# A change to a kernel

A Trainium2 kernel in raw Bass. Each change is traced through the code before it is run; then its result is given, and at the end why.

## The inputs

The reference program's inputs, by name, type and shape:

~~~text
L0_attn_x: float32 [4, 2048, 512]
L0_attn_wq: float32 [512, 512]
L0_attn_wk: float32 [512, 512]
L0_attn_wv: float32 [512, 512]
L0_attn_wo: float32 [512, 512]
L0_ffn_Wq: float32 [512, 512]
L0_ffn_bq: float32 [512]
L0_ffn_Wk: float32 [512, 512]
L0_ffn_bk: float32 [512]
L0_ffn_Wv: float32 [512, 512]
L0_ffn_bv: float32 [512]
L0_ffn_Wp: float32 [512, 512]
L0_ffn_bp: float32 [512]
L0_ffn_Wr: float32 [15, 512]
L0_ffn_br: float32 [15]
L0_ffn_Ws: float32 [2, 512]
L0_ffn_bs: float32 [2]
L0_ffn_temperature: float32 [16, 1, 1]
L0_ffn_query_embedding: float32 [16, 1, 32]
~~~

## The kernel

This version passes the check below. Parts that the changes do not touch are left out, as marked.

~~~python
from contextlib import ExitStack
import concourse.bass as bass
from concourse import mybir
F32 = mybir.dt.float32
F16 = mybir.dt.float16
BF16 = mybir.dt.bfloat16
I32 = mybir.dt.int32
ALU = mybir.AluOpType
ACT = mybir.ActivationFunctionType
AX = mybir.AxisListType
P = 128
B, S, D, H, HD = 4, 2048, 512, 16, 32
HG = P // HD
NG = H // HG
KC = D // P
# ... lines 16 to 18 left out
BT = 4
BN = BT * P
NB = S // BN
QN = 512
NQ = S // QN
NBLK = NIG * NB
W6 = 6 * P
Q_, K_, V_, LQ_, LK_, LV_ = range(6)
NR, NS = 15, 2
NL = NR + NS
# ... lines 29 to 35 left out
XS = 2.0 ** 10
XN = 22.63
XC2 = (2 * XN) ** 2
KW = 2.0 ** 6
KS = 1.0 / (XS * KW)
CROW = 2.0 ** 15
# ... lines 42 to 44 left out
FIRST, LAST = -NB, NBLK
# ... lines 46 to 93 left out
    return sum(gate_block(i) is not None for i in range(FIRST, min(s, LAST)))
# ... lines 95 to 97 left out
for s_ in range(FIRST, LIGHT):
# ... lines 99 to 103 left out
for s_ in range(LIGHT, LAST):
# ... lines 105 to 113 left out
FIN_BUF, FIN_PREV, FIN_LOADS = [], [], []
for u_, (kind_, t_) in enumerate(USES):
# ... lines 116 to 131 left out
def build(nc, x_d, w6_d, wop_d, wg_d, bqkv_d, bp_d, bg_d, temp_d, qe_d, out_d):
# ... lines 133 to 140 left out
    with ExitStack() as ctx:
        def sem(name):
            return ctx.enter_context(nc.semaphore(name))
# ... lines 144 to 152 left out
        def sb(name, shape, dt=F32):
            off = cursor[0]
            cursor[0] += size(shape, dt)
            return at(name, shape, dt, off)
        ident, causal = sb("ident", [P, P]), sb("causal", [P, P])
        headmask, headmask_b = sb("headmask", [P, HG]), sb("headmask_b", [P, HG], BF16)
        ones = sb("ones", [P, P])
        blockden, ones_v = sb("blockden", [P, P]), sb("ones_v", [P, HD])
        crow_ones = sb("crow_ones", [P, BN], F16)
        crow = sb("crow", [P, P], F16)
        bp, bg = sb("bp", [P, D]), sb("bg", [P, NL])
        bcol = sb("bcol", [P, NG, 3])
        bqs, bvs, c2 = sb("bqs", [P, NG]), sb("bvs", [P, NG]), sb("c2", [P, NG])
        bkr = sb("bkr", [1, D])
        cq, fac = sb("cq", [P, H]), sb("fac", [P, H])
        lam, lamflag, inv_c, shift_c = (sb(n, [P, NG]) for n in ("lam", "lamflag", "inv_c", "shift_c"))
        s_w, s_v, u_w = sb("s_w", [P, 1]), sb("s_v", [P, 1]), sb("u_w", [P, 1])
        f_o, f_h, v1_one, den_one, eps1 = (sb(n, [P, 1]) for n in ("f_o", "f_h", "v1_one", "den_one", "eps1"))
        s_o, s_g, u_o, u_h, u_g = (sb(n, [P, 1]) for n in ("s_o", "s_g", "u_o", "u_h", "u_g"))
        wg_hi, wg_lo = sb("wg_hi", [P, KC, NL], F16), sb("wg_lo", [P, KC, NL], F16)
# ... lines 173 to 178 left out
        cmean, cshift = sb("cmean", [1, P]), sb("cshift", [1, P])
# ... lines 180 to 215 left out
        phqT, phkT = sb("phqT", [P, BN]), sb("phkT", [P, BN])
# ... lines 217 to 228 left out
        wop_raw = sb("wop_raw", [P, 2, KC, D])
        assert cursor[0] <= a2_
        cursor[0] = a2_
        w_raw = [None] + [sb(f"w_raw{g}", [P, KC, W6]) for g in range(1, NG)]
# ... lines 233 to 235 left out
        brow_b, et, esq, xsum = sb("brow_b", [P, NG, 3 * P]), sb("et", [P, H, HD]), sb("esq", [P, H, HD]), sb("xsum", [P, KC * P])
        wg_raw, ones_b, mats_g = sb("wg_raw", [P, KC, NL]), sb("ones_b", [P, P], BF16), sb("mats_g", [P, NG, 6])
        assert cursor[0] <= a1, (cursor[0], a1)
        cursor[0] = a3
        w_raw[0] = sb("w_raw0", [P, KC, W6])
        x_in += [sb(f"x_in{i}", [P, D]) for i in range(2, TT)]
        (temp, tnt, tsc, e2, tb, hk, a2, ra2, ratio, ratio_p, a0h, ra0, a_h, b_h, qa2, akrow, quarter) = (
            sb(n, [P, H]) for n in ("temp", "tnt", "tsc", "e2", "tb", "hk", "a2", "ra2", "ratio", "ratio_p", "a0h", "ra0",
                                    "a_h", "b_h", "qa2", "akrow", "quarter"))
        qa2m, lamr, mquarter = (sb(n, [P, NG]) for n in ("qa2m", "lamr", "mquarter"))
        mats, norm2, rnorm, t1, t2 = sb("mats", [P, 6]), sb("norm2", [P, 5]), sb("rnorm", [P, 5]), sb("t1", [P, 1]), sb("t2", [P, 1])
        assert cursor[0] <= nc.sbuf_usable_end, (cursor[0], nc.sbuf_usable_end)
        ps = ctx.enter_context(nc.psum_tensor("ps", [P, 8, 512], F32))
        bank = [ps[:, i, :] for i in range(8)]
        OUT = 4
        X1, X0, X2 = bank[5], bank[6], bank[7]
        const_in, wraw_in, wop_in = sem("const_in"), [sem(f"wraw_in{g}") for g in range(NG)], sem("wop_in")
        w_stored = sem("w_stored")
        x_first = [sem(f"x_first{i}") for i in range(TT // BT)]
        w_loaded = [sem(f"w_loaded{a}") for a in range(6)]
        xt_loaded, xt_stored, xb_loaded = ([sem(f"{n}{s}") for s in range(2)] for n in ("xt_loaded", "xt_stored", "xb_loaded"))
        y_loaded, y_stored = ([sem(f"{n}{s}") for s in range(2)] for n in ("y_loaded", "y_stored"))
        y_late = sem("y_late")
        fin_loaded = [sem(f"fin_loaded{s}") for s in range(NFIN_LATE)]
        o_stored, h_stored = sem("o_stored"), sem("h_stored")
        den_out, den_in, rden_out, rden_in, dl_out, dl_in, rdl_out, rdl_in, rq_out, rq_in = (
            sem(n) for n in ("den_out", "den_in", "rden_out", "rden_in", "dl_out", "dl_in", "rdl_out", "rdl_in", "rq_out", "rq_in"))
        settled, pool_const, dve_link, act_const, pool_pow = (
            sem(n) for n in ("settled", "pool_const", "dve_link", "act_const", "pool_pow"))
        temp_ready, ratio_ready, qa2_ready, norm2_ready, scales_ready, e2_ready = (
# ... lines 266 to 272 stand in the diff
        k_proj, khi_done, klo_done, ksq_done, kmax_mm, kmax_red = (
            sem(n) for n in ("k_proj", "khi_done", "klo_done", "ksq_done", "kmax_mm", "kmax_red"))
        q_proj, qb_done, ssq_mm, ss_kept, rn_done, rns_done, rq_mm, rq_kept, qs_done, qhi_done, qlo_done = (
            sem(n) for n in ("q_proj", "qb_done", "ssq_mm", "ss_kept", "rn_done", "rns_done", "rq_mm", "rq_kept", "qs_done",
                             "qhi_done", "qlo_done"))
        v_proj, v_kept = sem("v_proj"), sem("v_kept")
        kmx1_ready, bound_turned, flag_ready = (sem(n) for n in ("kmx1_ready", "bound_turned", "flag_ready"))
        ql_proj, kl_proj, ql_part, kl_part, phq_done, phk_done, phk_turned, pk_kept = (
            sem(n) for n in ("ql_proj", "kl_proj", "ql_part", "kl_part", "phq_done", "phk_done", "phk_turned", "pk_kept"))
        scan_done, pz_ready, dl_mm, dl_kept, rdl_done = (sem(n) for n in ("scan_done", "pz_ready", "dl_mm", "dl_kept", "rdl_done"))
        at_done, am_ready, kv_done, kv_kept, state_ready, num_done, num_kept, o1_ready, ohi_done, olo_done = (
            sem(n) for n in ("at_done", "am_ready", "kv_done", "kv_kept", "state_ready", "num_done", "num_kept", "o1_ready", "ohi_done",
                             "olo_done"))
        scan_staged, scan_scored, scan_max, scan_turned, scan_row, scan_dve = (
            sem(n) for n in ("scan_staged", "scan_scored", "scan_max", "scan_turned", "scan_row", "scan_dve"))
        scored, exped, weighted, summed, out_kept, den_done, den_kept, rden_done, hm_done, hhi_done, hlo_done = (
            sem(n) for n in ("scored", "exped", "weighted", "summed", "out_kept", "den_done", "den_kept", "rden_done", "hm_done",
                             "hhi_done", "hlo_done"))
        fin_used, lg_kept, gate_z, gate_exp, gain_ready, y_biased, yo_done, y_done = (
            sem(n) for n in ("fin_used", "lg_kept", "gate_z", "gate_exp", "gain_ready", "y_biased", "yo_done", "y_done"))
# ... lines 293 to 295 left out
        N_SPLITS = 6 * NG + KC
        def split_group(s):
# ... lines 298 to 304 stand in the diff
            return slice(h * HD, (h + 1) * HD)
        def cols128(j):
            return slice(j * P, (j + 1) * P)
        block = ctx.enter_context(nc.Block())
        @block.sync
        def _(sp):
# ... lines 311 to 316 left out
            for dst, src in (
                (bp[:], bp_d.partition_broadcast(P)),
                (bg[:], bg_d.partition_broadcast(P)),
                (temp[:], temp_d.partition_broadcast(P)),
                (et[:].rearrange("p h e -> p (h e)"), qe_d.partition_broadcast(P)),
                (wg_raw[:], wg_d),
                (brow_b[:].rearrange("p g n -> p (g n)"), bqkv_d.rearrange("g n -> (g n)").partition_broadcast(P)),
            ):
                sp.dma_start(dst, src).then_inc(const_in, 16)
            with nc.allow_non_contiguous_dma(reason="a few biases, once"):
# ... lines 327 to 335 stand in the diff
                sp.wait_ge(x_turned, t - 1 if t >= TT + 2 else t - TT + 1)
                sp.dma_start(x_in[t % 2][:], x_d[t // TT, token_rows(t), :]).then_inc(xt_loaded[t % 2], 16)
# ... lines 338 to 342 left out
            def load_block(n):
                first = (n // (NB * NG) * NB + n % NB) * BT
                for i in range(2):
                    sp.wait_ge(xt_stored[i], (first + BT) // 2 * 32)
                if n >= 2:
                    sp.wait_ge(ql_proj, n - 1)
                for tile, src in ((x_hi, xhi_d), (x_lo, xlo_d)):
                    sp.dma_start(tile[n % 2][:].rearrange("p t k n -> p t (k n)"),
                                 src[first:first + BT].rearrange("t p e -> p t e")).then_inc(xb_loaded[n % 2], 16)
# ... lines 352 to 355 left out
            def block_tiles(n):
                first = (n // (NB * NG) * NB + n % NB) * BT
# ... lines 358 to 373 left out
            def load_use(kind, t):
                u = USE_AT[kind, t]
                f = t // BT
                last = (f // NB * NG + NG - 1) * NB + f % NB
# ... lines 378 to 585 left out
            for t in range(L0, NT):
                add_bias(t)
# ... lines 588 to 597 stand in the diff
                    act.wait_ge(n2_done, g - 1)
                s_.activation(wsq[g % 2][:], w_raw[g][:], ACT.Square).then_inc(wsq_ready, 1)
            def square_wop(i):
                act.wait_ge(wop_in, 16)
# ... lines 602 to 604 left out
                for k in range(2):
                    ins = s_.activation(flat[:, k * 2 * D:(k + 1) * 2 * D].rearrange("p (a n) -> p a n", a=2),
                                        wop_raw[:, :, 2 * i + k, :], ACT.Square)
# ... lines 608 to 610 left out
            def split_w(g, a):
# ... lines 612 to 614 left out
                s_.activation((ws_hi if g else w_hi)[:, a], w_raw[g][:, :, a * P:(a + 1) * P], ACT.Copy, scale=s_w[:, 0:1]
                              ).then_inc(whi_split, 1)
            def split_wop(k):
                s_.activation(wop_hi[:, :, k, :], wop_raw[:, :, k, :], ACT.Copy, scale=s_o[:, 0:1]).then_inc(whi_split, 1)
            def keep_x(t, bk):
                act.wait_ge(x_turned, t + 1)
                if t >= 2:
                    act.wait_ge(xt_stored[t % 2], t // 2 * 32)
                    act.wait_ge(x_summed, min(t - 1, TT))
# ... lines 624 to 629 stand in the diff
                    square_wop(t - 10)
                if t == NORMS_AT + 1:
# ... lines 632 to 634 left out
            def keep_q(n):
# ... lines 636 to 638 left out
                s_.activation(sq[:], X1, ACT.Square, bias=bqs[:, g:g + 1], scale=1.0 / XS)
                act.wait_ge(qlo_done, n)
                s_.activation(qb[:], X1, ACT.Identity, bias=bqs[:, g:g + 1], scale=1.0 / XS).then_inc(qb_done, 1)
            def keep_ss(n):
                act.wait_ge(ssq_mm, n + 1)
                act.wait_ge(rn_done, n)
                s_.activation(ss[:], X2[:, 0:BT * HG], ACT.Copy).then_inc(ss_kept, 1)
            def keep_rq(n):
                act.wait_ge(rq_mm, n + 1)
                act.wait_ge(rq_out, n * 16)
# ... lines 649 to 654 stand in the diff
                act.wait_ge(k_proj, n + 1)
                s_.activation(k_hi[n // NB % 2][:, n % NB * BN:(n % NB + 1) * BN], X0, ACT.Copy, scale=KS).then_inc(khi_done, 1)
# ... lines 657 to 660 left out
            def keep_v(n, i):
                act.wait_ge(v_proj, 2 * n + i + 1)
                act.wait_ge(num_done, n)
                both = X2.rearrange("p (t a n) -> p t a n", t=2, a=2)
                first = n % NB * BT + 2 * i
                s_.activation(v[n // NB % 2][:, first:first + 2, :], both[:, :, 0, :], ACT.Copy)
                s_.activation(vl[:, 2 * i:2 * i + 2, :], both[:, :, 1, :], ACT.Copy).then_inc(v_kept, 1)
            def phi_parts(src, proj, part, used):
# ... lines 669 to 671 left out
                s_.activation(r1[:], src, ACT.Identity, bias=1.0, scale=u_w[:, 0:1]).then_inc(part, 1)
# ... lines 673 to 819 left out
        def _(pe):
            t_ = nc.tensor
            pe.wait_ge(pool_const, POOL_CONST)
            def norms(g):
# ... lines 824 to 826 left out
                for a in range(2):
                    for k in range(KC):
                        last = t_.matmul(bank[2 * (g % 2) + a][:, 0:3 * P], ones_b[:], wsq[g % 2][:, k, a * 3 * P:(a + 1) * 3 * P],
                                         start=(k == 0), stop=(k == KC - 1))
                last.then_inc(n2_done, 1)
            def norms_wop(i):
# ... lines 833 to 835 left out
                for k in range(2):
                    for a in range(2):
                        last = t_.matmul(bank[a], ones_b[:], flat[:, (2 * k + a) * D:(2 * k + a + 1) * D],
                                         start=(i == 0 and k == 0), stop=(i == 1 and k == 1))
                if i:
                    for k in range(KC):
                        last = t_.matmul(bank[OUT][:, 0:NL], ones_b[:], flat[:, 4 * D + k * NL:4 * D + (k + 1) * NL],
                                         start=(k == 0), stop=(k == KC - 1))
                last.then_inc(n2_done, 1)
            def turn_x(t, bk):
                pe.wait_ge(ln_done, t + 1)
                for k in range(KC):
                    last = t_.transpose(bk[:, cols128(k)], x_in[t if t < TT else t % 2][:, cols128(k)], ident[:])
                last.then_inc(x_turned, 1)
            for t in range(TT):
                if t >= 3:
                    pe.wait_ge(xlo_kept, t - 2)
                turn_x(t, (X0, X1, X2)[t % 3])
                if t in (3, 5, 7, 9):
# ... lines 855 to 867 stand in the diff
            def pairs(k):
                return ((w_hi, x_hi, k == 0), (w_hi, x_lo, False), (w_lo, x_hi, False))
            def project(dst, a, n, ks, close=True):
                for k in ks:
                    for w, x, first in pairs(k):
                        last = t_.matmul(dst, w[:, a, k, :], x[n % 2][:, :, k, :], start=first,
                                         stop=(close and k == KC - 1 and w is w_lo))
                return last
            def project_v(n, i):
                for j in range(2):
                    for k in range(KC):
                        for w, x, first in pairs(k):
                            last = t_.matmul(X2[:, j * 2 * P:(j + 1) * 2 * P], x[n % 2][:, 2 * i + j, k, :],
                                             w[:, V_::LV_ - V_, k, :], start=first, stop=(k == KC - 1 and w is w_lo))
                last.then_inc(v_proj, 1)
# ... lines 883 to 886 left out
            def total(m, bk=X2):
                pe.wait_ge(summed, (m + 1) * N_ADDS)
                for h in range(HG):
                    last = t_.matmul(bk[rows32(h), :], ones_v[:], acc[:, h, :], start=True, stop=True)
                last.then_inc(den_done, 1)
            def linear_den(n):
                pe.wait_ge(pz_ready, n + 1)
                t_.matmul(X1, blockden[:], zc[:], start=True, stop=True).then_inc(dl_mm, 1)
            def mean_k(g):
                pe.wait_ge(xbar_ready, g // NG + 1)
                weights_in(K_, g)
                for k in range(KC):
                    last = t_.matmul(X0[0:1, 0:P], xbar[:, k, :], w_hi[:, K_, k, :], start=(k == 0), stop=(k == KC - 1))
                last.then_inc(mean_done, 1)
            def sum_q(n):
                pe.wait_ge(qb_done, n + 1)
                for j in range(BT):
# ... lines 904 to 912 stand in the diff
                pe.wait_ge(pk_kept, p + 1)
                pe.wait_ge(v_kept, 2 * p + 2)
                for j in range(BT):
                    last = t_.matmul(X1[:, cols128(j)], pk[:, j, :], vl[:, j, :], start=True, stop=True)
                last.then_inc(kv_done, 1)
            def key(n):
                weights_in(K_, n // NB)
                pe.wait_ge(crow_ready, n // NB + 1)
                project(X0, K_, n, range(KC), close=False)
                t_.matmul(X0, crow[:], crow_ones[:], start=False, stop=True).then_inc(k_proj, 1)
            def numerators(p):
                for j in range(BT):
                    i = p * BT + j
                    pe.wait_ge(state_ready, i + 1)
                    t_.matmul(X1[:, cols128(j)], st[:, i % NST, :], phqT[:, cols128(j)], start=True, stop=True)
                    for h in range(HG):
                        last = t_.matmul(X1[rows32(h), cols128(j)], vl[:, j, rows32(h)], am[:, h, j, :], start=False, stop=True,
                                         skip_group_check=True)
                last.then_inc(num_done, 1)
            def turn_r(n):
# ... lines 933 to 938 stand in the diff
                pe.wait_ge(phk_done, n + 1)
                for j in range(BT):
                    last = t_.transpose(X1[:, cols128(j)], phkT[:, cols128(j)], ident[:])
                last.then_inc(phk_turned, 1)
            def branch(dst, use, a, ks=range(KC)):
# ... lines 944 to 946 left out
                for k in ks:
                    for i, w in ((0, wop_hi), (0, wop_lo), (1, wop_hi)):
                        last = t_.matmul(dst, operand[:, i, k, :], w[:, a, k, :], start=(k == 0 and i == 0 and w is wop_hi),
                                         stop=(k == KC - 1 and i == 1))
                if ks[-1] == KC - 1:
                    last.then_inc(fin_used, 1)
            def gates(f, bk):
                for j in range(BT):
                    u = USE_AT["g", f * BT + j]
                    pe.wait_ge(fin_loaded[FIN_BUF[u]], FIN_LOADS[u] * 16)
                    for k in range(KC):
                        for i, w in ((0, wg_hi), (0, wg_lo), (1, wg_hi)):
                            last = t_.matmul(bk[:, j * NL:(j + 1) * NL], fin[FIN_BUF[u]][:, i, k, :], w[:, k, :],
# ... lines 960 to 967 left out
            def score(m, kt, wide):
# ... lines 969 to 972 left out
                for kk, qq in ((kh, qh), (kh, ql), (kl, qh)):
                    for h in range(HG):
                        last = t_.matmul(bank[h], kk[rows32(h), cols128(kt)], qq[rows32(h), :], start=(kk is kh and qq is qh),
                                         stop=(kk is kl and not wide))
                if wide:
                    for h in range(HG):
                        last = t_.matmul(bank[h], mone[rows32(h), :], mrow[rows32(h), m % NB * QN:(m % NB + 1) * QN], start=False,
                                         stop=True)
                last.then_inc(scored, 1)
            def weigh(m, kt):
# ... lines 983 to 986 left out
                for h in range(HG):
                    last = t_.matmul(bank[OUT][rows32(h), :], v[m // NB % 2][:, kt, rows32(h)], prob[i % 3][:, h, :],
                                     start=(kt == 0), stop=(kt == TT - 1))
                last.then_inc(weighted, 1)
            def step(s, wide):
                n, p, mp, t = prepared(s), trailing(s), ended(s), norm_tile(s)
                for kt in range(TT):
# ... lines 994 to 1015 left out
                    if kt == 3 and p is not None:
                        pe.wait_ge(am_ready, 2 * p + 2)
# ... lines 1018 to 1026 left out
                    if kt == 5:
                        if n is not None:
                            pe.wait_ge(klo_done, n + 1)
                        if t is not None:
                            turn_x(t, X0)
                        if n is not None:
                            pe.wait_ge(qb_done, n + 1)
# ... lines 1034 to 1039 stand in the diff
                    if kt == 7 and n is not None:
                        pe.wait_ge(kmax_red, n + 1)
# ... lines 1042 to 1045 left out
                        project(X0, LK_, n, (0, 1))
                    if kt == 8 and n is not None:
                        project(X0, LK_, n, (2, 3)).then_inc(kl_proj, 1)
                        if n % NB == NB - 1:
                            pe.wait_ge(rq_kept, n + 1)
                            pe.wait_ge(kmx1_ready, n // NB + 1)
                            t_.transpose(X1[0:1, 0:HG], kmx1[:], ident[0:HG, 0:HG]).then_inc(bound_turned, 1)
# ... lines 1053 to 1098 left out
                    if kt == 14 and out_tile(s) is not None:
                        pe.wait_ge(kv_kept, n + 1)
# ... lines 1101 to 1107 stand in the diff
                            pe.wait_ge(y_done, out_tile(s) + 1)
                        linear_den(n)
# ... lines 1110 to 1112 left out
            for s in range(FIRST, 0):
# ... lines 1114 to 1136 left out
            for ig in range(NIG):
# ... lines 1138 to 1140 left out
                for h in range(HG):
                    with pe.Fori(0, TT) as r:
                        pe.wait_ge(scan_staged, ig * SCANS + h * TT + r + 2)
                        pe.wait_ge(scan_row, ig * SCANS + h * TT + r + 1)
                        for i in range(4):
                            keys = slice(i * 512, (i + 1) * 512)
                            kh, kl = k_hi[ig % 2], k_lo[ig % 2]
                            for kk, qi in ((kh, 0), (kh, 1), (kl, 0)):
                                last = t_.matmul(bank[i], scan_q[rows32(h), qi, :], kk[rows32(h), keys],
# ... lines 1150 to 1159 left out
        def _(dve):
# ... lines 1161 to 1171 left out
            def temps(i):
                if i == 0:
                    dve.wait_ge(const_in, N_CONST)
                    link(v_.tensor_scalar(tnt[:], temp[:], -1.0, None, ALU.mult))
                    v_.tensor_tensor(tnt[:], tnt[:], temp[:], ALU.min).then_inc(temp_ready, 1)
                elif i == 1:
                    dve.wait_ge(act_const, 1)
                    v_.tensor_scalar(tnt[:], tnt[:], 1.0, None, ALU.add).then_inc(temp_ready, 1)
                else:
                    dve.wait_ge(act_const, 2)
                    link(v_.scalar_tensor_tensor(tsc[:], temp[:], 0.0, tnt[:], ALU.max, ALU.add))
                    link(v_.tensor_scalar(tsc[:], tsc[:], HD ** -0.5, None, ALU.mult))
                    link(v_.tensor_tensor(et[:], et[:], tsc[:].unsqueeze(2).broadcast_to([P, H, HD]), ALU.mult))
                    link(v_.tensor_tensor(esq[:], et[:], et[:], ALU.mult))
                    link(v_.tensor_reduce(e2[:], esq[:], AX.X, ALU.add))
                    link(v_.tensor_tensor(tnt[:], tsc[:], tsc[:], ALU.mult))
                    link(v_.tensor_tensor(tb[:], e2[:], tnt[:], ALU.add))
                    link(v_.tensor_scalar(tb[:], tb[:], 2.0, TINY, ALU.mult, ALU.max))
# ... lines 1190 to 1208 left out
            def scale_wk(g):
                wk = w_raw[g][:, :, K_ * P:(K_ + 1) * P].rearrange("p k (h e) -> p k h e", h=HG)
                for k in range(KC):
                    ins = v_.tensor_tensor(wk[:, k], wk[:, k], akrow[:, g * HG:(g + 1) * HG].unsqueeze(2).broadcast_to([P, HG, HD]), ALU.mult)
                ins.then_inc(ak_ready, 1)
            def scales():
                dve.wait_ge(pool_pow, 1)
                link(v_.tensor_scalar(t1[:], rnorm[:, 0:1], 2.0 ** 15, None, ALU.mult))
                power_of_two(s_w[:], t1[:])
                link(v_.reciprocal(t1[:], s_w[:]))
                dve.wait_ge(pool_pow, 2)
                link(v_.tensor_scalar(a0h[:], ratio_p[:], 2.0 ** 9, None, ALU.mult))
                power_of_two(a0h[:], a0h[:])
# ... lines 1222 to 1224 left out
                lam_h = lam[:].unsqueeze(2).broadcast_to([P, NG, HG])
                link(v_.tensor_tensor(by_group(a_h), by_group(a0h), lam_h, ALU.mult))
# ... lines 1227 to 1232 stand in the diff
                dve.wait_ge(n2_done, NG + 2)
                v_.tensor_reduce(t2[:], bank[OUT][:, 0:NL], AX.X, ALU.max)
                link(v_.tensor_reduce(t1[:], ps[:, 0:2, :], AX.XY, ALU.max))
                v_.tensor_scalar(norm2[:, 3:4], t1[:], TINY, None, ALU.max)
                v_.tensor_scalar(norm2[:, 4:5], t2[:], TINY, None, ALU.max).then_inc(norm2_ready, 1)
            def split_w(g, a):
# ... lines 1239 to 1242 left out
                v_.scalar_tensor_tensor(lo[:, a], w_raw[g][:, :, a * P:(a + 1) * P], s_w[:, 0:1], hi[:, a], ALU.mult, ALU.subtract
                                        ).then_inc(wlo_split, 1)
            def split_wop(k):
                dve.wait_ge(whi_split, 6 * NG + k + 1)
                v_.scalar_tensor_tensor(wop_lo[:, :, k, :], wop_raw[:, :, k, :], s_o[:, 0:1], wop_hi[:, :, k, :], ALU.mult, ALU.subtract
                                        ).then_inc(wlo_split, 1)
            def x_of(t):
                return x_in[t if t < TT else t % 2]
            def tile_stats(t):
# ... lines 1252 to 1257 left out
                v_.tensor_scalar(rstd_in[:, t % 2:t % 2 + 1], mv[:, t % 2, 1:2], LN_EPS, XS ** -2, ALU.add, ALU.mult).then_inc(ln_stat, 1)
            def normalise(t):
                dve.wait_ge(ln_pow, t + 1)
                v_.tensor_scalar(x_of(t)[:], x_of(t)[:], mv[:, t % 2, 0:1], rstd[:, t % 2:t % 2 + 1], ALU.subtract, ALU.mult).then_inc(ln_done, 1)
            def keep_x(t, bk):
# ... lines 1263 to 1265 left out
                v_.tensor_tensor(xt_lo[t % 2][:].rearrange("p k n -> p (k n)"), bk, xt_hi[t % 2][:].rearrange("p k n -> p (k n)"), ALU.subtract
                                 ).then_inc(xlo_kept, 1)
            def sum_x(t):
                link(v_.tensor_reduce(xpart[:, :, t % TT], xt_hi[t % 2][:], AX.X, ALU.add))
                if t % TT == TT - 1:
# ... lines 1271 to 1282 stand in the diff
                if 1 <= i <= TT:
# ... lines 1284 to 1291 stand in the diff
                    bounds()
                if i == NORMS_AT + 1:
                    scales()
                if i == NORMS_AT + 3:
                    norms_wop()
            for a in range(6):
                split_w(0, a)
# ... lines 1299 to 1304 stand in the diff
            link(v_.tensor_scalar(b_h[:], b_h[:], CQK, None, ALU.mult))
            link(v_.tensor_tensor(cq[:], tsc[:], b_h[:], ALU.mult))
            link(v_.tensor_tensor(fac[:], a_h[:], a_h[:], ALU.mult))
            link(v_.reciprocal(fac[:], fac[:]))
            link(v_.scalar_tensor_tensor(fac[:], fac[:], 1.02, tb[:], ALU.mult, ALU.mult))
            link(v_.tensor_scalar(lamflag[:], lam[:], -1.0, 1.0, ALU.mult, ALU.add))
            link(v_.tensor_scalar(lamflag[:], lamflag[:], 1e30, None, ALU.mult))
            link(v_.tensor_tensor(shift_c[:], lam[:], lam[:], ALU.mult))
            link(v_.tensor_scalar(shift_c[:], shift_c[:], CQK, None, ALU.mult))
# ... lines 1314 to 1321 stand in the diff
            link(v_.tensor_reduce(t1[:], bv, AX.XY, ALU.max))
            link(v_.tensor_reduce(t2[:], bv, AX.XY, ALU.min))
            link(v_.scalar_tensor_tensor(t1[:], t2[:], -1.0, t1[:], ALU.mult, ALU.max))
            link(v_.tensor_tensor(t2[:], norm2[:, 2:3], rnorm[:, 2:3], ALU.mult))
            link(v_.scalar_tensor_tensor(t1[:], t2[:], XN, t1[:], ALU.mult, ALU.add))
            link(v_.reciprocal(t2[:], t1[:]))
# ... lines 1328 to 1334 left out
            for dst, f in ((v1_one, f_o), (den_one, f_h)):
                link(v_.reciprocal(t1[:], f[:]))
                link(v_.tensor_tensor(dst[:], s_v[:], t1[:], ALU.mult))
            link(v_.tensor_scalar(eps1[:], v1_one[:], ATT_EPS, None, ALU.mult))
# ... lines 1339 to 1370 stand in the diff
                dve.wait_ge(rq_mm, n)
                v_.tensor_tensor(rns[:].rearrange("p h t -> p t h"), rn[:].rearrange("p (t h) -> p t h", t=BT),
                                 cq[:, g * HG:(g + 1) * HG].unsqueeze(1).broadcast_to([P, BT, HG]), ALU.mult).then_inc(rns_done, 1)
# ... lines 1374 to 1400 left out
            def phi_k(n):
                dve.wait_ge(kl_part, n + 1)
                dve.wait_ge(at_done, 2 * n)
                v_.scalar_tensor_tensor(phkT[:], e1[:], 1.0, r1[:], ALU.min, ALU.max).then_inc(phk_done, 1)
            def phi_q(n):
                dve.wait_ge(ql_part, n + 1)
                dve.wait_ge(num_done, n)
                v_.scalar_tensor_tensor(phqT[:], e1[:], 1.0, r1[:], ALU.min, ALU.max).then_inc(phq_done, 1)
            def scan_k(n):
                dve.wait_ge(phk_done, n + 1)
                dve.wait_ge(dl_mm, n)
                v_.tensor_tensor_scan(zc[:], ones[:, 0:1].broadcast_to([P, BN]), phkT[:],
                                      zcarry[:, 0:1] if n % NB else 0.0, ALU.mult, ALU.add).then_inc(scan_done, 1)
                dve.wait_ge(scan_done, n + 1)
                v_.tensor_copy(zcarry[:], zc[:, BN - 1:BN])
            def weigh_z(p):
                dve.wait_ge(phq_done, p + 1)
                v_.tensor_tensor(zc[:], zc[:], phqT[:], ALU.mult).then_inc(pz_ready, 1)
# ... lines 1419 to 1426 stand in the diff
                if p % NB == 0:
                    v_.memset(st[:, 0, :], 0.0).then_inc(state_ready, 1)
                dve.wait_ge(kv_kept, p + 1)
                for j in range(BT if p % NB < NB - 1 else BT - 1):
                    i = p * BT + j
                    dve.wait_ge(state_ready, i + 1)
                    v_.tensor_tensor(st[:, (i + 1) % NST, :], st[:, i % NST, :], kvm[:, j].rearrange("p h e -> p (h e)"), ALU.add).then_inc(state_ready, 1)
            def invert_dl(p):
                dve.wait_ge(dl_in, (p + 1) * 16)
                v_.reciprocal(rdl_c[:], rdl_c[:]).then_inc(rdl_done, 1)
# ... lines 1437 to 1440 left out
            def split_o(p):
                dve.wait_ge(ohi_done, p + 1)
                dve.wait_ge(o_stored, p * 32)
                v_.tensor_tensor(o_lo[:], o1[:], o_hi[:], ALU.subtract).then_inc(olo_done, 1)
# ... lines 1445 to 1491 left out
            def gate_gains(f):
# ... lines 1493 to 1495 left out
                link(v_.tensor_reduce(zsum[:, :, 2], z[:, :, NL:NZ], AX.X, ALU.add))
                link(v_.reciprocal(zrec[:], zsum[:, :, 0:2]))
                link(v_.tensor_tensor(share[:, :, 0:NS], z[:, :, NR:NL], zrec[:, :, 1:2].broadcast_to([P, BT, NS]), ALU.mult))
                v_.tensor_tensor(share[:, :, 2], share[:, :, 0], share[:, :, 1], ALU.add)
# ... lines 1500 to 1502 left out
                link(v_.scalar_tensor_tensor(gain[:], share[:, :, 2], 2.0, share[:, :, 3], ALU.mult, ALU.add))
                v_.tensor_scalar(gain_h[:, f % 2, :], gain[:], u_h[:, 0:1], None, ALU.mult).then_inc(gain_ready, 1)
                dve.wait_ge(gain_ready, f + 1)
# ... lines 1506 to 1515 stand in the diff
                                add_late(pr)
# ... lines 1517 to 1583 left out
                    if kt == 12 and mp is not None:
                        split_h(mp)
# ... lines 1586 to 1592 stand in the diff
                step(s)
            for ig in range(NIG):
# ... lines 1595 to 1671 left out
~~~

## The check

Each version is built for the chip and then run in the instruction-level simulator with its race detector on. The run must end, and the outputs must be finite and agree with the reference within bounds. A version can fail by a data race, a semaphore race, a deadlock, NaN or inf, wrong values, a read of memory that it has not written, or a refusal by the build. The simulator fills memory that was never written with NaN and refuses most reads of bytes that still belong to an earlier tile. The race detector takes semaphore waits and drains, with what follows from them, as order. Queue order serves between TensorE's matmuls and transposes, except in the row-tile case below; on another engine it does not order a compute instruction's write after an earlier compute instruction's read, whatever the distance. It also counts as data races, when nothing orders them, two engines on one PSUM bank and 32-partition quadrant, reads included; two matmuls from different row tiles of one tiling mode into one bank and quadrant; and two Pool instructions in which different Q7 cores both read or both write the same 16 partitions, the cores being counted from each operand's start partition. A wait on an engine's compute instruction covers its earlier compute instructions. Most reads of SBUF or PSUM bytes last written under another tensor's name are refused, padding included.

## Change 1, to the kernel above

~~~diff
--- before.py
+++ after.py
@@ -266,7 +266,7 @@
             sem(n) for n in ("temp_ready", "ratio_ready", "qa2_ready", "norm2_ready", "scales_ready", "e2_ready"))
         wsq_ready, n2_done, n2_kept, ak_ready, whi_split, wlo_split = (
             sem(n) for n in ("wsq_ready", "n2_done", "n2_kept", "ak_ready", "whi_split", "wlo_split"))
-        e_turned, setup_done, kvm_cleared = sem("e_turned"), sem("setup_done"), sem("kvm_cleared")
+        e_turned, setup_done, kvm_cleared, headmask_ready = (sem(n) for n in ("e_turned", "setup_done", "kvm_cleared", "headmask_ready"))
         ln_stat, ln_pow, ln_done, x_summed = sem("ln_stat"), sem("ln_pow"), sem("ln_done"), sem("x_summed")
         x_turned, xhi_kept, xlo_kept, xbar_ready = (sem(n) for n in ("x_turned", "xhi_kept", "xlo_kept", "xbar_ready"))
         mean_done, crow_ready = sem("mean_done"), sem("crow_ready")
@@ -298,7 +298,7 @@
             g = s - FIRST + 1
             return g if g < NG else None
         SCAN_STEPS = 3
-        NORMS_AT = 12
+        NORMS_AT, TEMPS_AT = 12, (4, 5, 7)
         def states_after(n):
             return (n + 1) * BT + (1 if n % NB < NB - 1 else 0)
         def rows32(h):
@@ -327,9 +327,6 @@
                 sp.dma_start(bcol[:], bqkv_d.rearrange("g (a p) -> p g a", p=P)).then_inc(const_in, 16)
             for i in range(1, TT // BT):
                 load_first(i)
-            for g in range(NG):
-                sp.dma_start(w_raw[g][:], w6_d[g]).then_inc(wraw_in[g], 16)
-            sp.dma_start(wop_raw[:], wop_d).then_inc(wop_in, 16)
             for started in (scan_staged, scan_scored, scan_max, scan_turned, scan_row, scan_dve):
                 sp.sem_inc(started, 1)
             def load_x(t):
@@ -588,10 +585,9 @@
         @block.scalar
         def _(act):
             s_ = nc.scalar
-            act.wait_ge(temp_ready, 1)
-            s_.activation(tnt[:], tnt[:], ACT.Exp).then_inc(act_const, 1)
-            act.wait_ge(temp_ready, 2)
-            s_.activation(tnt[:], tnt[:], ACT.Ln).then_inc(act_const, 1)
+            for g in range(NG):
+                act.dma_start(w_raw[g][:], w6_d[g]).then_inc(wraw_in[g], 16)
+            act.dma_start(wop_raw[:], wop_d).then_inc(wop_in, 16)
             def square_w(g):
                 act.wait_ge(wraw_in[g], 16)
                 if g >= 2:
@@ -624,6 +620,12 @@
                 s_.activation(xt_hi[t % 2][:].rearrange("p k n -> p (k n)"), bk, ACT.Copy).then_inc(xhi_kept, 1)
             for t in range(TT):
                 keep_x(t, (X0, X1, X2)[t % 3])
+                if t == 1:
+                    act.wait_ge(temp_ready, 1)
+                    s_.activation(tnt[:], tnt[:], ACT.Exp).then_inc(act_const, 1)
+                if t == 2:
+                    act.wait_ge(temp_ready, 2)
+                    s_.activation(tnt[:], tnt[:], ACT.Ln).then_inc(act_const, 1)
                 if t in (2, 4, 6, 8):
                     square_w(t // 2 - 1)
                 if t in (10, 11):
@@ -649,6 +651,7 @@
                 s_.activation(rq_c[:], X1[0:HG * BT, 0:P], ACT.Copy).then_inc(rq_kept, 1)
             def split_q(n):
                 g = n // NB % NG
+                act.wait_ge(setup_done, 2)
                 act.wait_ge(qs_done, n + 1)
                 s_.activation(q_hi[n % NRING][:], qb[:], ACT.Identity, bias=c2[:, g:g + 1]).then_inc(qhi_done, 1)
             def split_k(n):
@@ -855,13 +858,14 @@
                     norms(t // 2 - 1)
                 if t in (11, 12):
                     norms_wop(t - 11)
-            pe.wait_ge(e2_ready, 1)
-            pe.wait_ge(n2_kept, NG)
-            for g in range(NG):
-                last = t_.transpose(bank[2][:, cols128(g)], esq[:, g * HG:(g + 1) * HG, :].rearrange("p h e -> p (h e)"), ident[:])
-            last.then_inc(e_turned, 1)
             pe.wait_ge(xlo_kept, TT)
-            pe.wait_ge(setup_done, 1)
+            pe.wait_ge(wlo_split, 6)
+            def turn_e():
+                pe.wait_ge(e2_ready, 1)
+                pe.wait_ge(n2_kept, NG)
+                for g in range(NG):
+                    last = t_.transpose(bank[2][:, cols128(g)], esq[:, g * HG:(g + 1) * HG, :].rearrange("p h e -> p (h e)"), ident[:])
+                last.then_inc(e_turned, 1)
             def weights_in(a, ig):
                 if ig:
                     pe.wait_ge(w_loaded[a], ig * 32)
@@ -904,9 +908,10 @@
                     last = t_.matmul(X2[:, j * HG:(j + 1) * HG], sq[:, cols128(j)], headmask[:], start=True, stop=True)
                 last.then_inc(ssq_mm, 1)
             def key_query(p, i):
+                to = (bank[0], bank[1]) if i and p < NB - 1 else (X0, X2)
                 for j in range(BT):
                     for h in (2 * i, 2 * i + 1):
-                        last = t_.matmul((X0, X2)[h % 2][:, cols128(j)], phkT[rows32(h), cols128(j)], phqT[rows32(h), cols128(j)],
+                        last = t_.matmul(to[h % 2][:, cols128(j)], phkT[rows32(h), cols128(j)], phqT[rows32(h), cols128(j)],
                                          start=True, stop=True)
                 last.then_inc(at_done, 1)
             def key_values(p):
@@ -933,6 +938,7 @@
                 pe.wait_ge(rns_done, n + 1)
                 t_.transpose(X1[0:HG * BT, 0:P], rns[:].rearrange("p h t -> p (h t)"), ident[:]).then_inc(rq_mm, 1)
             def sum_k(n):
+                pe.wait_ge(headmask_ready, 1)
                 pe.wait_ge(ksq_done, n + 1)
                 t_.matmul(X1[0:HG, :], headmask_b[:], ksq[:], start=True, stop=True).then_inc(kmax_mm, 1)
             def turn_phk(n):
@@ -1034,6 +1040,8 @@
                             if p is not None:
                                 pe.wait_ge(num_kept, p + 1)
                             sum_k(n)
+                    if kt == 5 and s == FIRST:
+                        turn_e()
                     if kt == 6 and n is not None:
                         pe.wait_ge(v_kept, 2 * n + 1)
                         project_v(n, 1)
@@ -1101,7 +1109,8 @@
                         pe.wait_ge(y_done, out_tile(s))
                         branch(X1, ("h", out_tile(s)), 1)
                     if kt == 15 and n is not None:
-                        pe.wait_ge(am_ready, 2 * n + 1)
+                        if n >= NB - 1:
+                            pe.wait_ge(am_ready, 2 * n + 1)
                         key_query(n, 1)
                         pe.wait_ge(kv_kept, n + 1)
                         if out_tile(s) is not None:
@@ -1227,6 +1236,9 @@
                 v_.tensor_scalar(akrow[:], a_h[:], t1[:, 0:1], KW, ALU.mult, ALU.mult).then_inc(scales_ready, 1)
                 dve.wait_ge(scales_ready, 1)
                 scale_wk(0)
+                link(v_.tensor_scalar(s_v[:], s_w[:], XS, None, ALU.mult))
+                v_.tensor_scalar(bqs[:], bcol[:, :, 0], s_w[:, 0:1], None, ALU.mult)
+                v_.reciprocal(u_w[:], s_v[:]).then_inc(setup_done, 1)
             def by_group(t):
                 return t[:].rearrange("p (g h) -> p g h", g=NG)
             def norms_wop():
@@ -1271,12 +1283,22 @@
                     link(v_.tensor_reduce(xmean[:], xpart[:], AX.X, ALU.add))
                     dve.wait_ge(mean_done, t // TT * NG)
                     v_.tensor_scalar(xbar[:].rearrange("p k o -> p (k o)"), xmean[:], 1.0 / S, None, ALU.mult).then_inc(xbar_ready, 1)
+            def shift_k(g):
+                gc = cols128(g % NG)
+                dve.wait_ge(mean_done, g + 1)
+                dve.wait_ge(k_proj, g * NB)
+                link(v_.tensor_tensor(cmean[:], X0[0:1, 0:P], bkr[:, gc], ALU.add))
+                link(v_.tensor_tensor(cshift[:], bkr[:, gc], cmean[:], ALU.subtract))
+                link(v_.tensor_scalar(crow[0:1, :], cshift[:], 1.0 / CROW, None, ALU.mult))
+                v_.scalar_tensor_tensor(crow[HD:HD + 1, :], cshift[:], 1.0 / CROW, crow[0:1, :], ALU.mult, ALU.subtract
+                                        ).then_inc(crow_ready, 1)
             v_.memset(crow[:], 0.0)
             v_.memset(crow_ones[:], CROW)
             v_.memset(mone[:], CROW)
             v_.memset(mrow[:], 0.0)
             v_.memset(scan_m[:], 0.0)
             dve.wait_ge(pool_const, POOL_CONST)
+            v_.tensor_copy(headmask_b[:], headmask[:]).then_inc(headmask_ready, 1)
             for i in range(TT + 3):
                 if i < TT:
                     tile_stats(i)
@@ -1284,8 +1306,8 @@
                     normalise(i - 1)
                 if i >= 3:
                     keep_x(i - 3, (X0, X1, X2)[(i - 3) % 3])
-                if i in (1, 2, 4):
-                    temps(i // 2)
+                if i in TEMPS_AT:
+                    temps(TEMPS_AT.index(i))
                 if i in (7, 9, 11, NORMS_AT):
                     norms_of(min((i - 7) // 2 + (i == NORMS_AT), NG - 1))
                 if i == NORMS_AT:
@@ -1299,6 +1321,12 @@
             dve.wait_ge(x_summed, TT)
             link(v_.tensor_reduce(xmean[:], xsum[:].rearrange("p (k n) -> p k n", k=KC), AX.X, ALU.add))
             v_.tensor_scalar(xbar[:].rearrange("p k o -> p (k o)"), xmean[:], 1.0 / S, None, ALU.mult).then_inc(xbar_ready, 1)
+            link(v_.tensor_tensor(bkr[:].rearrange("o (g h e) -> o g h e", g=NG, h=HG),
+                                   brow_b[0:1, :, P:2 * P].rearrange("o g (h e) -> o g h e", h=HG),
+                                   a_h[0:1, :].rearrange("o (g h) -> o g h", g=NG).unsqueeze(3).broadcast_to([1, NG, HG, HD]),
+                                   ALU.mult))
+            link(v_.tensor_scalar(bkr[:], bkr[:], XS * KW, None, ALU.mult))
+            shift_k(0)
             lam_h = lam[:].unsqueeze(2).broadcast_to([P, NG, HG])
             link(v_.reciprocal(ra0[:], a0h[:]))
             link(v_.tensor_tensor(by_group(b_h), by_group(ra0), lam_h, ALU.mult))
@@ -1314,8 +1342,6 @@
             link(v_.reciprocal(inv_c[:], shift_c[:]))
             link(v_.tensor_scalar(shift_c[:], shift_c[:], SHIFT / CROW, None, ALU.mult))
             v_.tensor_tensor(esq[:], et[:], b_h[:].unsqueeze(2).broadcast_to([P, H, HD]), ALU.mult).then_inc(e2_ready, 1)
-            link(v_.tensor_scalar(s_v[:], s_w[:], XS, None, ALU.mult))
-            link(v_.reciprocal(u_w[:], s_v[:]))
             link(v_.tensor_scalar(t1[:], rnorm[:, 1:2], 2.0 ** 15 / XN, None, ALU.mult))
             power_of_two(f_o[:], t1[:])
             bv = brow_b[:, :, 2 * P:3 * P]
@@ -1339,32 +1365,12 @@
             for dst, f, s in ((u_o, f_o, s_o), (u_h, f_h, s_o), (u_g, f_h, s_g)):
                 link(v_.tensor_tensor(t1[:], f[:], s[:], ALU.mult))
                 link(v_.reciprocal(dst[:], t1[:]))
-            v_.tensor_scalar(bqs[:], bcol[:, :, 0], s_w[:, 0:1], None, ALU.mult)
             v_.tensor_scalar(bvs[:], bcol[:, :, 2], f_h[:, 0:1], None, ALU.mult)
-            link(v_.tensor_tensor(bkr[:].rearrange("o (g h e) -> o g h e", g=NG, h=HG),
-                                   brow_b[0:1, :, P:2 * P].rearrange("o g (h e) -> o g h e", h=HG),
-                                   a_h[0:1, :].rearrange("o (g h) -> o g h", g=NG).unsqueeze(3).broadcast_to([1, NG, HG, HD]),
-                                   ALU.mult))
-            v_.tensor_scalar(bkr[:], bkr[:], XS * KW, None, ALU.mult)
             v_.tensor_scalar(ones_v[:], ones[:, 0:HD], den_one[:, 0:1], None, ALU.mult)
-            v_.tensor_copy(headmask_b[:], headmask[:])
             v_.tensor_scalar(blockden[:].rearrange("p (h e) -> p h e", h=HG), headmask[:].unsqueeze(2).broadcast_to([P, HG, HD]),
                              v1_one[:, 0:1], None, ALU.mult)
-            for g in range(1, NG):
-                scale_wk(g)
             link(v_.tensor_scalar(wg_hi[:], wg_raw[:], s_g[:, 0:1], None, ALU.mult))
             v_.scalar_tensor_tensor(wg_lo[:], wg_raw[:], s_g[:, 0:1], wg_hi[:], ALU.mult, ALU.subtract)
-            dve.wait_ge(e_turned, 1)
-            v_.tensor_copy(c2[:], bank[2].rearrange("p (g n) -> p g n", g=NG)[:, :, 0]).then_inc(setup_done, 1)
-            def shift_k(g):
-                gc = cols128(g % NG)
-                dve.wait_ge(mean_done, g + 1)
-                dve.wait_ge(k_proj, g * NB)
-                link(v_.tensor_tensor(cmean[:], X0[0:1, 0:P], bkr[:, gc], ALU.add))
-                link(v_.tensor_tensor(cshift[:], bkr[:, gc], cmean[:], ALU.subtract))
-                link(v_.tensor_scalar(crow[0:1, :], cshift[:], 1.0 / CROW, None, ALU.mult))
-                v_.scalar_tensor_tensor(crow[HD:HD + 1, :], cshift[:], 1.0 / CROW, crow[0:1, :], ALU.mult, ALU.subtract
-                                        ).then_inc(crow_ready, 1)
             def scale_rn(n):
                 g = n // NB % NG
                 dve.wait_ge(rn_done, n + 1)
@@ -1419,8 +1425,9 @@
             def mask(p, i):
                 dve.wait_ge(at_done, 2 * p + i + 1)
                 dve.wait_ge(num_done, p)
+                first = 0 if i and p < NB - 1 else 6
                 v_.tensor_tensor(am[:, 2 * i:2 * i + 2],
-                                 ps[:, 6:8, :].rearrange("p u (t n) -> p u t n", t=BT),
+                                 ps[:, first:first + 2, :].rearrange("p u (t n) -> p u t n", t=BT),
                                  causal[:].unsqueeze(1).unsqueeze(1).broadcast_to([P, 2, BT, P]), ALU.mult).then_inc(am_ready, 1)
             def states(p):
                 dve.wait_ge(num_done, p)
@@ -1506,10 +1513,15 @@
             def step(s):
                 n, p, mp, t = prepared(s), trailing(s), ended(s), norm_tile(s)
                 for kt in range(TT):
+                    if kt == 1 and s < 0 and split_group(s) is not None:
+                        scale_wk(split_group(s))
                     if kt in SPLITS and split_group(s) is not None and s < 0:
                         split_w(split_group(s), SPLITS.index(kt))
                     if kt in SPLITS_WOP and s == -1:
                         split_wop(SPLITS_WOP.index(kt))
+                    if kt == 6 and s == FIRST:
+                        dve.wait_ge(e_turned, 1)
+                        v_.tensor_copy(c2[:], bank[2].rearrange("p (g n) -> p g n", g=NG)[:, :, 0]).then_inc(setup_done, 1)
                     for s1 in (s - 1, s):
                         for pr, slots in late(s1):
                             if (s1 - s) * TT + slots[1] + 1 == kt:
@@ -1586,7 +1598,6 @@
                     if kt == 13 and n is not None:
                         split_q(n)
             v_.memset(kvm[:], 0.0).then_inc(kvm_cleared, 1)
-            shift_k(0)
             wide_reg = dve.alloc_register("wide_dve")
             home = nc.cur_bb
             for s in range(FIRST, 0):
~~~

### Trace

1. Hunks in order.
 - `headmask_ready` is added. `TEMPS_AT = (4, 5, 7)` is added.
 - The weight DMAs move from SP to the head of ACT's stream: `w_raw[g]`, `wop_raw`, with `wraw_in[g]`, `wop_in`.
 - ACT's Exp and Ln on `tnt` move behind `keep_x(1)` and `keep_x(2)`.
 - `split_q` gains `setup_done` >= 2.
 - PE: the transposes of `esq` into bank 2 become `turn_e`, run at kt 5 of step FIRST. The wait on `setup_done` 1 becomes `wlo_split` 6.
 - `key_query(p, 1)` and `mask(p, 1)` use banks 0 and 1 for p < 3, and one `am_ready` wait is limited to n >= 3.
 - `sum_k` waits for `headmask_ready`.
 - DVE: `s_v`, `bqs`, `u_w` move into `scales()`; `headmask_b` moves before the tile loop; `bkr` and `shift_k(0)` move before the remaining constants; `scale_wk(1..3)` moves to kt 1 of the negative steps; the copy to `c2` moves to kt 6 of FIRST.

2. Weight DMAs. Each semaphore belongs to one transfer and still gets 16. `square_w` waits for `wraw_in[g]` and `square_wop` for `wop_in`. The transfers need nothing earlier, and ACT and SP both issue HWDGE. The issuing order across engines had no consumer, so the move adds no hazard.

3. Can Exp/Ln deadlock? DVE at i=4 does `normalise(3)`, `keep_x(1)`, then `temps(0)`. ACT has finished `keep_x(1)` before waiting for `temp_ready` 1, so DVE's `keep_x(1)` can run and the wait ends. At i=5 DVE runs `keep_x(2)`; ACT runs Exp, then `keep_x(2)`, then waits for `temp_ready` 2. `temps(1)` waits for `act_const` 1, already raised, and supplies 2. At i=7 `temps(2)` waits for `act_const` 2. ACT raises it before `square_w(0)`, and `norms_of(0)` at i=7 comes after `temps(2)` in the body. No cycle appears in these lines. Pool's place for its ratio powers is left out.

4. Constants in `scales()`. `s_w` comes from `power_of_two`, and `s_v` is linked before the reciprocal to `u_w`. `bqs` reads `bcol`, whose arrival DVE took with `dve.wait_ge(const_in, N_CONST)` in `temps(0)`, i=4, while scales runs at i=13. Does PE's lost wait leave ACT reading `bqs` or `u_w` unordered? PE waits for `wlo_split` 6, raised by DVE's `split_w(0, 5)` after the loop; a wait on that instruction covers DVE's earlier ones. ACT's `keep_q` then inherits it through the projection. Covered.

5. PE's new start. `w_lo` is covered directly by `wlo_split` 6. `w_hi` is covered because each DVE split reads `hi` after ACT's split. `mean_k(0)` still waits for `xbar_ready` 1, which DVE raises before `shift_k(0)`. `shift_k(0)` waits for `mean_done` 1 and `k_proj` 0, so DVE waits on PE only after giving `xbar_ready`. PE in turn needs no later setup value for `mean_k(0)`. Then `key(0)` waits for `crow_ready` 1. The bank X0 read by `cmean` is therefore finished before `project(X0, K_...)`. `bkr` uses `a_h`, made in scales, and its in-place scale is now linked before `shift_k` reads it.

6. `headmask_b` is written after `pool_const` on DVE, and PE reads it in `sum_k` behind `headmask_ready` 1. `headmask` itself is a Pool constant. `blockden` is read by `linear_den` behind `pz_ready`, raised in a DVE step after setup. `ones_v` is read in `total`, first for a scored block, after PE has passed such a wait. Both are ordered.

7. `turn_e` and `c2`. PE waits for `e2_ready` 1 (raised before DVE's steps) and `n2_kept` 4, then writes bank 2, last used by `norms`. DVE reads it behind `e_turned` 1 and raises `setup_done` to 2. Is there a cycle? PE reaches kt 5 only after `klo_done`, `qb_done` and `ksq_done`. DVE stops at the start of kt 6. A cycle would close if one of those were produced by DVE at kt 6 or later, or by ACT behind `split_q`. `split_q` waits for `qs_done`, which needs the rq transpose behind `ssq_mm`. ACT raises `qb_done` in `keep_q`, before any of that. The exact step slots for `klo_done` and `ksq_done` on DVE and ACT are left out. Nothing printed closes a cycle. Both increments of `setup_done` come from DVE in order, so value 2 has one meaning.

8. Banks 0 and 1, by hand. Step -4, n=0: `key_query(0, 1)` writes banks 0 and 1 without `am_ready` 1. The earlier user, DVE's `tensor_reduce` in `norms_wop`, lies before `wlo_split` 6. `mask(0, 1)` has first = 0 and reads `ps[:, 0:2]`, which matches. Step -3: kt 3 waits `am_ready` 2, so both masks of p=0 are read before kt 15 rewrites banks 0, 1. `mask(0, 0)` on X0/X2 has finished already by the wait for `am_ready` 2 at kt 1, where before it was `mask(0, 1)` that held these banks. Step -1, n=3: both sides choose X0/X2 (3 < 3 is false), and the wait `am_ready` 2n+1 = 7 stands because 3 >= NB-1. Banks 0 and 1 last hold p=2, read before kt 3 of step -1; scoring starts at s=0. Later heads have p >= 4 and keep X0/X2. `am` is still guarded by `num_done`.

9. `scale_wk(g)` inside steps: s=-4 takes g=1, s=-3 g=2, s=-2 g=3; at s=-1 `split_group` gives None. ACT's `split_w` of K must see `ak_ready` g+1; DVE places the scaling ahead of `split_w` in kt 1. A slot at kt 0 would have DVE wait for ACT before scaling, but `SPLITS` is left out. DVE's own reread of `w_raw[g]` is behind ACT's `whi_split`, which follows `ak_ready`. The squares of `w_raw[g]` are finished since `n2_done` was taken.

10. Lifetimes. `akrow` sits in the region begun by `cursor[0] = a3`, with `w_raw0`, `x_in2..`, `t1`, `norm2`. It is now read until step -2, and the scratch is used by DVE while PE and ACT already run n=0. Do step buffers lie on it? The steady buffers at lines 180 to 228, and a1 and a3, are left out. `esq` is last read by `turn_e` at kt 5 of FIRST, so it looks safe. `akrow` has no such support. This stays open: an overlay that a step writes before the last read of `akrow` would give a race or a refused read.

11. Weighing. The visible semaphores, banks and counts agree. The riskiest visible access is `key_query(n, 1)` without `am_ready`, closed by `pe.wait_ge(am_ready, 2 * p + 2)` at kt 3 and by the bank choice that `mask` mirrors. The open risk is the a3 overlay with `akrow` and the setup scratch, then hidden slots that could close a cycle. The forecast is a pass with moderate confidence; should it fail, a data race over aliased setup bytes is most likely.

Verdict before the run: it passes the check (chance of passing: 64 in 100).

### Result

The version read memory that it had not written, or went out of bounds.

~~~text
RuntimeError: Attempt to read data for sbuf tensor akrow_246 (id: 203) accessed memory that's potentially conflicting with
  - o_hi_199 (line 147, 
~~~

## Trying a fix

Step 10 of the trace left this open: `akrow` lies behind `cursor[0] = a3`, and the message, cut after `line 147,`, names `o_hi_199` on its bytes. No block trails at s=-4, so `o_hi` likely first fills in s=-3, before `scale_wk(3)` in s=-2. All three scalings must read `akrow` in FIRST; that needs no extra space.

~~~diff
--- before.py
+++ after.py
@@ -1514,6 +1514,7 @@
                 n, p, mp, t = prepared(s), trailing(s), ended(s), norm_tile(s)
                 for kt in range(TT):
-                    if kt == 1 and s < 0 and split_group(s) is not None:
-                        scale_wk(split_group(s))
+                    if kt == 1 and s == FIRST:
+                        for g in range(1, NG):
+                            scale_wk(g)
                     if kt in SPLITS and split_group(s) is not None and s < 0:
                         split_w(split_group(s), SPLITS.index(kt))
~~~

All reads of `akrow` now come at kt 1 of FIRST, where g=1 was already scaled. The first `o_hi` needs `am_ready`, which DVE raises later, so its write is ordered behind them. `ak_ready` still climbs 2, 3, 4 on one engine, and `scale_wk` waits for nothing. Risks are another early buffer on the same bytes, hidden by the cut message, and a hidden slot that closes a cycle or races around `turn_e` and banks 0 and 1. Chance of passing: 72 in 100.

The patched version passed the check.

The run confirms that `akrow` is read before its bytes pass to `o_hi`; it was not run on a chip. The patch cures the fault, adding no wait, but gives up spreading the scalings over three steps. "All reads of `akrow`" is false: `scale_wk(0)` reads it in `scales()`. "Must" is too strong: its own allocation would serve. When `o_hi` first fills, and behind what, was guessed from left-out lines.

## Why change 1 failed

The check's rule decides the case: most reads of SBUF or PSUM bytes last written under another tensor's name are refused, and this one was. Before the change, `scale_wk(0)` ran in `scales()` and `for g in range(1, NG): scale_wk(g)` during setup, so DVE had read `akrow` for every group before its first step. Program order on DVE alone does not hold back a write by another engine; the write of `o_hi` and its waits are left out, but the attention output follows `numerators`, which waits for `state_ready`, a signal that DVE raises in the steps, and a wait on that signal covers the earlier reads. On a chip, if the steady buffer is written before the read, the K columns of `w_raw[g]` would be scaled by attention output bytes, giving wrong values; not run.

The trace in hindsight. Step 10 reached the place: "`akrow` has no such support. This stays open". Step 11 then forecast a pass and named a data race as the likelier failure, although the check lists most reads of bytes under another name as refused. The printed code gave strong signs: `cursor[0] = a3` puts `akrow` with `w_raw0`, `x_in2..` and `t1`, and every passing use of `akrow` stood before the steps. The exact partner and the values of `a1` and `a3` lay in omitted lines.

Step 9 checked the order of `scale_wk` against its neighbours for `w_raw[g]` but did not ask where its other operand, `akrow`, lives. Step 11 also called `key_query(n, 1)` the riskiest visible access, while the moved read of `akrow` was riskier. The patched version differs from the failing one only in the step at which the scalings for g = 2 and 3 run, so it keeps the changed banks and waits.

To carry over. When a change moves a read later, as here from setup into the steps, find the allocation of each operand of the moved instruction; if it lies in setup scratch placed where the cursor was set by hand, its bytes may already belong to a loop buffer.
